# A change to a kernel

A Trainium2 kernel in Tile for eight cores. Each change is traced through the code before it is run; then its result is given, and at the end why.

## The inputs

From the reference program:

~~~python
kernel_name = 'mk_prb_d1_jaxref_r8_4e994b'
_drawn_inputs = setup_float32
def setup_float32(seed: int=0):
    np.random.seed(seed)
    _w = jnp.asarray
    def _L0_attn_setup():
        import jax, jax.numpy as jnp
        import numpy as np
        DIM = 128
        HEADS = 16
        HEAD_DIM = DIM // HEADS
        def get_rope_matrix(seq_len: int, dim: int) -> jnp.ndarray:
            half = dim // 2
            inv_freq = 1.0 / 10000.0 ** (jnp.arange(half, dtype=jnp.float32) / half)
            sinusoid = jnp.arange(seq_len, dtype=jnp.float32)[:, None] * inv_freq[None, :]
            return jnp.concatenate([jnp.cos(sinusoid), jnp.sin(sinusoid)], axis=-1)
        key = jax.random.key(0)
        ks = jax.random.split(key, 6)
        B, T, D = (2, 256, DIM)
        scale = 1.0 / np.sqrt(D)
        return {'x': jax.random.normal(ks[0], (B, T, D), dtype=jnp.float32), 'Wq': jax.random.normal(ks[1], (D, D), dtype=jnp.float32) * scale, 'Wk': jax.random.normal(ks[2], (D, D), dtype=jnp.float32) * scale, 'Wv': jax.random.normal(ks[3], (D, D), dtype=jnp.float32) * scale, 'Wo': jax.random.normal(ks[4], (D, D), dtype=jnp.float32) * scale, 'bo': jax.random.normal(ks[5], (D,), dtype=jnp.float32) * 0.01}
    _L0_attn_in = _L0_attn_setup()
    def _L0_ffn_setup():
        import jax, jax.numpy as jnp
        import numpy as np
        NUM_GEMMS = 8
        HIDDEN = 128
        INTER = 512
        key = jax.random.key(0)
        k_x, k_w1, k_b1, k_w2, k_b2 = jax.random.split(key, 5)
        x = jax.random.normal(k_x, (8, 256, HIDDEN), dtype=jnp.float32)
        s1 = 1.0 / np.sqrt(HIDDEN)
        s2 = 1.0 / np.sqrt(INTER)
        W1 = jax.random.uniform(k_w1, (NUM_GEMMS, INTER, HIDDEN), jnp.float32, -s1, s1)
        b1 = jax.random.uniform(k_b1, (NUM_GEMMS, INTER), jnp.float32, -s1, s1)
        W2 = jax.random.uniform(k_w2, (NUM_GEMMS, HIDDEN, INTER), jnp.float32, -s2, s2)
        b2 = jax.random.uniform(k_b2, (NUM_GEMMS, HIDDEN), jnp.float32, -s2, s2)
        return {'x': x, 'W1': W1, 'b1': b1, 'W2': W2, 'b2': b2}
    _L0_ffn_in = _L0_ffn_setup()
    _d = {'L0_attn_x': _L0_attn_in['x'], 'L0_attn_Wq': _L0_attn_in['Wq'], 'L0_attn_Wk': _L0_attn_in['Wk'], 'L0_attn_Wv': _L0_attn_in['Wv'], 'L0_attn_Wo': _L0_attn_in['Wo'], 'L0_attn_bo': _L0_attn_in['bo'], 'L0_ffn_W1': _L0_ffn_in['W1'], 'L0_ffn_b1': _L0_ffn_in['b1'], 'L0_ffn_W2': _L0_ffn_in['W2'], 'L0_ffn_b2': _L0_ffn_in['b2']}
    _x0 = _d['L0_attn_x']
    _d['L0_attn_x'] = jax.random.normal(jax.random.fold_in(jax.random.key(0), 1), (8, 512, 128), dtype=_x0.dtype)
    del _x0
    return _d
def setup_float32(seed=0):
    import zlib
    import numpy as np
    out = dict(_drawn_inputs(seed))
    spreads = {}
    factors = {'L0_attn_bo': 64.0,
     'L0_ffn_W1': 5.414,
     'L0_ffn_b1': 8.0,
     'L0_ffn_W2': 5.129,
     'L0_ffn_b2': 64.0}
    for name, (base, spread) in spreads.items():
        noise = np.random.default_rng([zlib.crc32(name.encode()), seed]).standard_normal(out[name].shape)
        drawn = base * np.exp(spread * noise) if base else spread * noise
        out[name] = jnp.asarray(drawn.astype(out[name].dtype))
    for name, factor in factors.items():
        out[name] = (out[name] * factor).astype(out[name].dtype)
    return out
def setup_inputs():
    return {k: jnp.asarray(v).astype(jnp.bfloat16) for k, v in setup_float32(0).items()}
~~~

## The kernel

This version passes the check below.

~~~python
import numpy as np
import concourse.bass as bass
import concourse.tile as tile
from concourse import mybir
from concourse.libnrt import ArmIdentity
from concourse.kernels.custom_comms.operand import get_peer_info
ALL = ("core_a", "core_b", "hbm")
T, D, H, HD, C = 512, 128, 16, 8, 4
EPS = 1e-5
BLOCKS = ((0, 0, 128), (2, 0, 96), (2, 96, 128))
GROUP = list(range(8))
SAFE = 35.0
def input_shard_spec():
    return {
        "L0_attn_x": (ALL, None, None),
        "L0_ffn_W1": (ALL, None, None),
        "L0_ffn_b1": (ALL, None),
        "L0_ffn_W2": (ALL, None, None),
        "L0_ffn_b2": (ALL, None),
    }
def _rope_gram():
    import ml_dtypes
    half = HD // 2
    inv = (1.0 / 10000.0 ** (np.arange(half, dtype=np.float32) / half)).astype(np.float32)
    ang = np.arange(T, dtype=np.float32)[:, None] * inv[None, :]
    r = np.concatenate([np.cos(ang), np.sin(ang)], axis=-1).astype(np.float64)
    g = np.kron(np.eye(H), r.T @ r)
    hi = g.astype(ml_dtypes.bfloat16)
    lo = (g - hi.astype(np.float64)).astype(ml_dtypes.bfloat16)
    return np.concatenate([hi, lo], axis=1)
def _send_to_rank0(tc, cc, sem, sent, every, y, last):
    pa_of = {ArmIdentity(k, n=128).logical: ArmIdentity(k, n=128).pa for k in range(128)}
    for arm in tc.SwitchCoreId([mybir.EngineType.Pool], n=128):
        rank = arm.logical % 8
        root = arm.logical - rank
        if rank:
            to = get_peer_info(arm.pa, pa_of[root])
            cc.remote_dma(
                every[:, rank - 1], y, remote_sem=sem, pid=to.peer_pid, routing_id=to.peer_routing_id,
                dma_engine_mask=to.peer_dma_mask, local_sem=sent,
            )
            cc.wait_inc(sent, bin(to.peer_dma_mask).count("1"), acquire_for_writing=[y], block_collective=last)
        else:
            cc.wait_entry_barrier(synchronizes=[every])
            inc = sum(bin(get_peer_info(pa_of[root + r], arm.pa).peer_dma_mask).count("1") for r in range(1, 8))
            cc.wait_inc(sem, inc, acquire=[every])
def kernel(tc, ins, outs):
    nc = tc.nc
    bf, f32 = mybir.dt.bfloat16, mybir.dt.float32
    ACT = mybir.ActivationFunctionType
    ALU = mybir.AluOpType
    ET = mybir.EngineType
    AX = mybir.AxisListType
    V = nc.vector
    x = ins["L0_attn_x"][0, :, :].rearrange("(p c) d -> p c d", c=C)
    out = outs[0]
    gram = nc.inline_tensor(_rope_gram(), name="rope_gram")
    scale = 1.0 / float(np.sqrt(np.float32(HD)))
    with tc.sbuf_pool(name="sb", bufs=1) as sb, tc.psum_pool(name="ps", bufs=3) as ps, tc.psum_pool(
        name="b0", bufs=1
    ) as pb0, tc.psum_pool(name="b1", bufs=1) as pb1:
        def keep(shape, name, dt=bf):
            return sb.tile(shape, dt, name=name)
        x_sb = keep([128, C, D], "x_sb")
        ident = keep([128, 128], "ident")
        cen = keep([128, 128], "cen")
        zero = keep([128, 128], "zero")
        wqkv = keep([128, 3, D], "wqkv")
        wc = keep([128, 3, D], "wc")
        slot0 = keep([128, 4, 4, HD], "slot0")
        gr = keep([128, 2, D], "gr")
        wo = keep([128, D], "wo")
        w1 = keep([128, 4, D], "w1")
        w2 = keep([128, 512], "w2")
        b1 = keep([128, 4], "b1")
        brow = keep([1, 2, D], "brow")
        every = [keep([128, 7, 2 * D], f"every{i}") for i in range(len(BLOCKS))]
        vpad = keep([128, C, 4, 4, 4, HD], "vpad")
        onesp = keep([128, 4, 4, HD], "onesp")
        ones = keep([128, 128], "ones")
        mask = keep([128, 4], "mask", f32)
        heads = keep([128, 32], "heads")
        xT = keep([128, 256], "xT")
        rstdb = keep([128, 2], "rstdb")
        lnv = keep([128, 2], "lnv", f32)
        half = keep([128, 2], "half", f32)
        kraw = keep([128, 256], "kraw", f32)
        qraw = keep([128, 2, 256], "qraw", f32)
        epst = keep([128, 1], "epst", f32)
        xn = keep([128, C, D], "xn")
        st = keep([128, C, 6], "st", f32)
        mv = keep([128, C, 2], "mv", f32)
        rstd = keep([128, C], "rstd", f32)
        xnT = keep([128, T], "xnT")
        kT = keep([128, T], "kT")
        qT = keep([128, T], "qT")
        qm = keep([128, 4, T], "qm")
        wo2 = keep([128, D], "wo2")
        wf = keep([128, D], "wf")
        bias = keep([128, D], "bias")
        row0 = keep([128, 128], "row0")
        w2T = keep([128, 4, D], "w2T")
        base = keep([128, C, D], "base", f32)
        sq = keep([128, 2, T], "sq")
        top = keep([64, 1], "top")
        row = keep([1, 64], "row", f32)
        worst = keep([1, 1], "worst", f32)
        flag = keep([1, 1], "flag", mybir.dt.int32)
        nc.scalar.preload_act_table_set("natural_log_exp_and_others")
        nc.sync.dma_start(out=x_sb[:, 0:2], in_=x[:, 0:2])
        nc.sync.dma_start(out=wqkv[:, 0, :], in_=ins["L0_attn_Wk"][:, :])
        nc.sync.dma_start(out=wqkv[:, 1, :], in_=ins["L0_attn_Wq"][:, :])
        nc.sync.dma_start(out=x_sb[:, 2:4], in_=x[:, 2:4])
        nc.sync.dma_start(out=wqkv[:, 2, :], in_=ins["L0_attn_Wv"][:, :])
        for c in range(0, 4, 2):
            nc.sync.dma_start(out=w2[:, c * 128 : (c + 2) * 128], in_=ins["L0_ffn_W2"][0, :, c * 128 : (c + 2) * 128])
        for c in range(4):
            nc.sync.dma_start(out=w1[:, c, :], in_=ins["L0_ffn_W1"][0, c * 128 : (c + 1) * 128, :])
        for i in range(2):
            nc.sync.dma_start(out=gr[:, i, :], in_=gram[:, i * D : (i + 1) * D])
        nc.sync.dma_start(out=wo[:], in_=ins["L0_attn_Wo"][:, :])
        with nc.allow_non_contiguous_dma(reason="512 bias values, once"):
            nc.sync.dma_start(out=b1[:], in_=ins["L0_ffn_b1"][0, :].rearrange("(c p) -> p c", p=128))
        nc.sync.dma_start(out=brow[:, 0, :], in_=ins["L0_ffn_b2"][:, :])
        nc.sync.dma_start(out=brow[:, 1, :], in_=ins["L0_attn_bo"][:].rearrange("(o d) -> o d", o=1))
        rank = nc.sync.partition_id()
        with tc.manual_schedule(engines={ET.Pool}):
            nc.gpsimd.memset(ident[:], 0.0)
            nc.gpsimd.affine_select(
                out=ident[:], in_=ident[:], compare_op=ALU.not_equal, fill=1.0, base=0, pattern=[[-1, 128]],
                channel_multiplier=1,
            )
            nc.gpsimd.memset(vpad[:, 0:2], 0.0)
        with tc.collective(
            replica_groups=[GROUP], shared_outs=[e[:] for e in every], sems=len(BLOCKS) + 1
        ) as cc, tc.manual_schedule(engines={ET.PE, ET.Activation, ET.DVE}):
            V.memset(zero[:], 0.0)
            V.memset(half[:], -0.5)
            V.memset(epst[:], EPS)
            V.memset(ones[:], 1.0)
            V.memset(onesp[:], 0.0)
            for s in range(4):
                V.memset(onesp[:, s, s, :], 1.0)
            V.memset(heads[:], 0.0)
            V.memset(bias[:], 0.0)
            V.memset(row0[:], 0.0)
            V.memset(row0[0:1, :], 1.0)
            V.memset(slot0[:], 0.0)
            V.memset(slot0[:, :, 0, :], 1.0)
            V.tensor_reduce(
                out=mask[:], in_=ident[:].rearrange("p (j s d) -> p s j d", j=4, s=4), axis=AX.XY, op=ALU.add
            )
            with nc.allow_low_precision("0 and 1"):
                V.tensor_reduce(out=heads[:, 0:H], in_=ident[:].rearrange("p (h d) -> p h d", h=H), axis=AX.X, op=ALU.add)
            V.tensor_scalar(out=cen[:], in0=ident[:], scalar1=-1.0 / D, scalar2=None, op0=ALU.add)
            warm = ps.tile([128, 2, 512], f32, tag="s", name="warm")
            def spin(k, n=128):
                for _ in range(k):
                    nc.tensor.matmul(warm[:, 0, 0:n], zero[:], zero[:, 0:n], start=True, stop=True)
            def hs(hf):
                return slice(hf * 256, hf * 256 + 256)
            def cs2(hf):
                return (2 * hf, 2 * hf + 1)
            def stats(hf):
                for c in cs2(hf):
                    V.bn_stats(out=st[:, c, :], in_=x_sb[:, c, :])
                for c in cs2(hf):
                    V.bn_aggr(out=mv[:, c, :], in_=st[:, c, :])
            def to_rstd(hf):
                c = slice(2 * hf, 2 * hf + 2)
                if hf == 0:
                    nc.scalar.activation(lnv[:], mv[:, c, 1], ACT.Ln, bias=epst[:])
                    nc.scalar.activation(rstdb[:], lnv[:], ACT.Exp, scale=-0.5)
                    nc.scalar.activation(rstd[:, c], lnv[:], ACT.Exp, scale=-0.5)
                else:
                    nc.gpsimd.tensor_scalar(out=rstd[:, c], in0=mv[:, c, 1], scalar1=EPS, scalar2=None, op0=ALU.add)
                    nc.gpsimd.tensor_tensor(out=rstd[:, c], in0=rstd[:, c], in1=half[:], op=ALU.pow)
            def norm(hf):
                for c in cs2(hf):
                    V.tensor_scalar(
                        out=xn[:, c, :], in0=x_sb[:, c, :], scalar1=mv[:, c, 0:1], scalar2=rstd[:, c : c + 1],
                        op0=ALU.subtract, op1=ALU.mult,
                    )
            def put_mask(hf, s):
                V.tensor_scalar(
                    out=qm[:, s, hs(hf)], in0=qT[:, hs(hf)], scalar1=mask[:, s : s + 1], scalar2=None, op0=ALU.mult
                )
            spin(17)
            xT_ps = pb0.tile([128, 256], bf, tag="b0", name="xT_ps")
            for c in range(2):
                nc.tensor.transpose(xT_ps[:, c * 128 : (c + 1) * 128], x_sb[:, c, :], ident[:])
            nc.scalar.copy(xT[:], xT_ps[:])
            stats(0)
            to_rstd(0)
            spin(1)
            for i, (pool, tag) in enumerate(((pb1, "b1"), (ps, "s"))):
                wc_ps = pool.tile([128, D], f32, tag=tag, name="wc_ps")
                nc.tensor.matmul(wc_ps[:], cen[:], wqkv[:, i, :], start=True, stop=True)
                if i == 0:
                    V.tensor_copy(wc[:, 0, :], wc_ps[:])
                else:
                    V.tensor_tensor(
                        out=wc[:, 1, :], in0=wc_ps[:], in1=slot0[:].rearrange("p j s d -> p (j s d)"), op=ALU.mult
                    )
                    V.tensor_copy(wc[:, 2, :], wc_ps[:])
                spin(1)
            kraw_ps = pb0.tile([128, 256], f32, tag="b0", name="kraw_ps")
            q0raw_ps = ps.tile([128, 256], f32, tag="s", name="q0raw_ps")
            rb = pb1.tile([128, 256], f32, tag="b1", name="rb")
            nc.tensor.matmul(kraw_ps[:], wc[:, 0, :], xT[:], start=True, stop=True)
            nc.scalar.copy(kraw[:], kraw_ps[:])
            for c in range(2):
                nc.tensor.matmul(
                    rb[:, c * 128 : (c + 1) * 128], rstdb[:, c : c + 1].broadcast_to([128, 128]), ident[:], start=True,
                    stop=True,
                )
            nc.tensor.matmul(q0raw_ps[:], wc[:, 1, :], xT[:], start=True, stop=True)
            nc.scalar.copy(qraw[:, 0, :], q0raw_ps[:])
            spin(2)
            qraw_ps = pb0.tile([128, 256], f32, tag="b0", name="qraw_ps")
            nc.tensor.matmul(qraw_ps[:], wc[:, 2, :], xT[:], start=True, stop=True)
            nc.scalar.copy(qraw[:, 1, :], qraw_ps[:])
            V.tensor_tensor(out=kT[:, 0:256], in0=kraw[:], in1=rb[:], op=ALU.mult)
            V.tensor_tensor(out=qm[:, 0, 0:256], in0=qraw[:, 0, :], in1=rb[:], op=ALU.mult)
            norm(0)
            V.tensor_tensor(out=qT[:, 0:256], in0=qraw[:, 1, :], in1=rb[:], op=ALU.mult)
            spin(4)
            def bank(shape, dt, name):
                return pb1.tile(shape, dt, tag="b1", name=name)
            def transp(t, hf):
                for i, c in enumerate(cs2(hf)):
                    nc.tensor.transpose(t[:, i * 128 : (i + 1) * 128], xn[:, c, :], ident[:])
            def projv(v_ps, hf):
                for i, c in enumerate(cs2(hf)):
                    nc.tensor.matmul(
                        v_ps[:, i].rearrange("p j s d -> p (j s d)"), xnT[:, c * 128 : (c + 1) * 128],
                        wqkv[:, 2, :], start=True, stop=True,
                    )
            def putv(v_ps, hf):
                for s in range(4):
                    V.tensor_copy(vpad[:, 2 * hf : 2 * hf + 2, :, s, s, :], v_ps[:, :, :, s, :])
            def step_x0():
                put_mask(0, 1)
                stats(1)
                to_rstd(1)
                t = bank([128, 256], bf, "xnT0_ps")
                transp(t, 0)
                V.tensor_copy(xnT[:, 0:256], t[:])
                put_mask(0, 2)
                put_mask(0, 3)
            def step_v0():
                v_ps = bank([128, 2, 4, 4, HD], f32, "v0_ps")
                projv(v_ps, 0)
                putv(v_ps, 0)
                norm(1)
                V.memset(vpad[:, 2:4], 0.0)
            def step_x1():
                t = bank([128, 768], bf, "xnT1_ps")
                transp(t, 1)
                for c in range(4):
                    nc.tensor.transpose(t[:, 256 + c * 128 : 384 + c * 128], w2[:, c * 128 : (c + 1) * 128], ident[:])
                V.tensor_copy(xnT[:, 256:512], t[:, 0:256])
                V.tensor_copy(w2T[:].rearrange("p c d -> p (c d)"), t[:, 256:768])
            def step_qk1():
                qk1 = bank([128, 2, 256], f32, "qk1")
                for i in range(2):
                    nc.tensor.matmul(qk1[:, i, :], wqkv[:, i, :], xnT[:, 256:512], start=True, stop=True)
                V.tensor_copy(kT[:, 256:512], qk1[:, 0, :])
                V.tensor_copy(qT[:, 256:512], qk1[:, 1, :])
            def step_v1():
                t = bank([128, 4, D], f32, "v1_ps")
                v_ps = t[:, 0:2].rearrange("p c (j s d) -> p c j s d", j=4, s=4)
                projv(v_ps, 1)
                nc.tensor.matmul(t[:, 2, :], gr[:, 0, :], wo[:], start=True, stop=False)
                nc.tensor.matmul(t[:, 2, :], gr[:, 1, :], wo[:], start=False, stop=True)
                for c in range(4):
                    nc.tensor.matmul(t[:, 3, :], w1[:, c, :], w2T[:, c, :], start=(c == 0), stop=(c == 3))
                putv(v_ps, 1)
                V.tensor_copy(wo2[:], t[:, 2, :])
                V.tensor_copy(wf[:], t[:, 3, :])
                for i, m in enumerate((kT, qT)):
                    V.tensor_tensor(out=sq[:, i, :], in0=m[:], in1=m[:], op=ALU.mult)
            def step_norms():
                n2 = bank([64, T], f32, "n2")
                for i in range(2):
                    nc.tensor.matmul(
                        n2[32 * i : 32 * i + 32, :], heads[:], sq[:, i, :], start=True, stop=True,
                        tile_position=(0, 32 * i), skip_group_check=True,
                    )
                with nc.allow_low_precision("a bound"):
                    V.tensor_reduce(out=top[:], in_=n2[:], axis=AX.X, op=ALU.max)
                for s in range(4):
                    put_mask(1, s)
            def step_flag():
                t = bank([1, 256], f32, "flag_ps")
                bT = t[:, 128:160].bitcast(bf)
                nc.tensor.transpose(bT, top[:], ident[0:64, 0:64])
                for c in range(4):
                    nc.tensor.matmul(t[:, 0:D], b1[:, c : c + 1], w2T[:, c, :], start=(c == 0), stop=False)
                for i in range(2):
                    nc.tensor.matmul(t[:, 0:D], ones[0:1, 0:1], brow[:, i, :], start=False, stop=(i == 1))
                V.tensor_copy(row[:], bT)
                V.tensor_copy(bias[0:1, :], t[:, 0:D])
                V.tensor_tensor(out=row[:, 0:32], in0=row[:, 0:32], in1=row[:, 32:64], op=ALU.mult)
                V.tensor_reduce(out=worst[:], in_=row[:, 0:32], axis=AX.X, op=ALU.max)
                V.tensor_scalar(
                    out=flag[:], in0=worst[:], scalar1=(SAFE / scale) ** 2, scalar2=None, op0=ALU.is_le
                )
            def step_ffn():
                f_ps = bank([128, C, D], f32, "f_ps")
                for c in range(C):
                    nc.tensor.matmul(f_ps[:, c, :], xnT[:, c * 128 : (c + 1) * 128], wf[:], start=True, stop=False)
                    nc.tensor.matmul(f_ps[:, c, :], row0[:], bias[:], start=False, stop=True)
                V.tensor_tensor(out=base[:], in0=f_ps[:], in1=x_sb[:], op=ALU.add)
            def safe_attention():
                avb = keep([128, T], "avb")
                vn = keep([128, C, 128], "vn")
                hm = keep([128, H], "hm", f32)
                av = keep([128, T], "av", f32)
                V.tensor_copy(hm[:], heads[:, 0:H])
                for c in range(C):
                    for s in range(4):
                        V.tensor_copy(
                            vn[:, c].rearrange("p (j s d) -> p j s d", j=4, s=4)[:, :, s, :], vpad[:, c, :, s, s, :]
                        )
                V.memset(av[:], 0.0)
                with tc.For_i(0, H, 1) as h:
                    qh = keep([128, T], "qh")
                    V.tensor_scalar(out=qh[:], in0=qT[:], scalar1=hm[:, bass.ds(h, 1)], scalar2=None, op0=ALU.mult)
                    o = ps.tile([128, T], f32, tag="s", name="o_ps")
                    for c in range(C):
                        cols = slice(c * 128, (c + 1) * 128)
                        sp = pb1.tile([128, T], f32, tag="b1", name="row_ps")
                        nc.tensor.matmul(sp[:], qh[:, cols], kT[:], start=True, stop=True)
                        nmx = sb.tile([128, 1], f32, tag="nmx", bufs=2, name="nmx")
                        rs = sb.tile([128, 1], f32, tag="rs", bufs=2, name="rs")
                        pr = sb.tile([128, T], bf, tag="pr", bufs=2, name="pr")
                        V.tensor_reduce(out=nmx[:], in_=sp[:], axis=AX.X, op=ALU.max)
                        V.tensor_scalar(out=nmx[:], in0=nmx[:], scalar1=-scale, scalar2=None, op0=ALU.mult)
                        nc.scalar.activation(pr[:], sp[:], ACT.Exp, bias=nmx[:], scale=scale, accum_out=rs[:])
                        V.reciprocal(rs[:], rs[:])
                        V.tensor_scalar(out=pr[:], in0=pr[:], scalar1=rs[:], scalar2=None, op0=ALU.mult)
                        tp = pb1.tile([128, C, 128], bf, tag="b1", name="tp_ps")
                        prT = sb.tile([128, C, 128], bf, tag="prT", bufs=2, name="prT")
                        for m in range(C):
                            nc.tensor.transpose(tp[:, m, :], pr[:, m * 128 : (m + 1) * 128], ident[:])
                        V.tensor_copy(prT[:], tp[:])
                        for m in range(C):
                            nc.tensor.matmul(o[:, cols], vn[:, m, :], prT[:, m, :], start=(m == 0), stop=(m == C - 1))
                    V.scalar_tensor_tensor(
                        out=av[:], in0=o[:], scalar=hm[:, bass.ds(h, 1)], in1=av[:], op0=ALU.mult, op1=ALU.add
                    )
                V.tensor_copy(avb[:], av[:])
                yp = pb1.tile([128, C, D], f32, tag="b1", name="ysafe_ps")
                for c in range(C):
                    nc.tensor.matmul(yp[:, c, :], avb[:, c * 128 : (c + 1) * 128], wo2[:], start=True, stop=True)
                V.tensor_tensor(out=base[:], in0=yp[:], in1=base[:], op=ALU.add)
                for b, y in ys.items():
                    bc, p0, p1 = BLOCKS[b]
                    nc.gpsimd.tensor_copy(y[p0:p1], base[p0:p1, bc : bc + 2, :])
                bc, p0, p1 = BLOCKS[-1]
                V.tensor_copy(yps[0][p0:p1, :], base[p0:p1, bc + 1, :])
                V.memset(accs[len(BLOCKS) - 1][:, 0, :], 0.0)
                V.memset(accs[len(BLOCKS) - 1][:, 1, :], 1.0)
            def width(b):
                return 2 * (BLOCKS[b][2] - BLOCKS[b][1])
            groups = []
            for b in range(len(BLOCKS)):
                per = 512 // width(b)
                if per < C:
                    todo = [(s, c) for c0 in range(0, C, per) for s in range(4) for c in range(c0, c0 + per)]
                else:
                    k = per // C
                    todo = [(s, c) for s0 in range(0, 4, k) for c in range(C) for s in range(s0, s0 + k)]
                for i in range(0, len(todo), per):
                    groups.append((b, todo[i : i + per], i == 0, i + per == len(todo)))
            accs, yps, ys = {}, [], {}
            def scores(g, spins):
                b, sc, _, _ = g
                bc, p0, p1 = BLOCKS[b]
                n = len(sc) * width(b)
                banks = [ps.tile([128, 2, 512], f32, tag="s", name="sps") for _ in range(2)]
                tiles = [t[:, :, 0:n].rearrange("p j (i n) -> p j i n", i=len(sc)) for t in banks]
                for _ in range(spins):
                    nc.tensor.matmul(
                        banks[0][:, 0, 0:128], zero[:], zero[:], start=True, stop=True, skip_group_check=True
                    )
                runs = [(i, s, c) for i, (s, c) in enumerate(sc) if i == 0 or c != sc[i - 1][1]]
                k = len(sc) // len(runs)
                for jp in range(2):
                    for i, s, c in runs:
                        for jj in range(2):
                            j = 2 * jp + jj
                            q = qm[32 * j : 32 * j + 32, s : s + k, bc * 128 : bc * 128 + 256]
                            nc.tensor.matmul(
                                tiles[jp][:, jj, i : i + k, :].rearrange("p s (c q) -> p s c q", c=2),
                                kT[32 * j : 32 * j + 32, c * 128 : (c + 1) * 128],
                                q.rearrange("p s (c q) -> p s c q", c=2)[:, :, :, p0:p1],
                                start=True, stop=True, tile_position=(32 * j, 0),
                            )
                return tiles
            def exps(g, tiles, cut=None):
                pts = []
                for jp, t in enumerate(tiles):
                    pt = sb.tile(list(t.shape), bf, tag="pt", bufs=6, name="pt")
                    k = t.shape[2]
                    for i, e in ((0, cut), (cut, k)) if cut and jp == 1 else ((0, k),):
                        nc.scalar.activation(pt[:, :, i:e], t[:, :, i:e], ACT.Exp, scale=scale)
                    pts.append(pt)
                return pts
            def pv(g, pts):
                b, sc, first, last = g
                n = width(b)
                tail = b == len(BLOCKS) - 1
                if b not in accs:
                    pool, tag = (pb0, "b0") if b % 2 == 0 else (pb1, "b1")
                    extra = D if tail else 0
                    whole = pool.tile([128, 2 * n + extra], f32, tag=tag, name="acc")
                    accs[b] = whole[:, 0 : 2 * n].rearrange("p (k n) -> p k n", k=2)
                    if extra:
                        yps.append(whole[:, 2 * n :])
                        ahead(b, 1, yps[0])
                acc = accs[b]
                for js in ((0, 1), (2, 3)) if tail else (range(4),):
                    for i, (s, c) in enumerate(sc):
                        for kind in range(2):
                            for j in js:
                                lhsT = vpad[:, c, j, s] if kind == 0 else onesp[:, s]
                                nc.tensor.matmul(
                                    acc[32 * j : 32 * j + 32, kind, :],
                                    lhsT.rearrange("p q d -> p (q d)"),
                                    pts[j // 2][:, j % 2, i, :],
                                    start=first and i == 0 and kind == 0 and not (tail and j == 3),
                                    stop=last and i == len(sc) - 1,
                                    skip_group_check=True,
                                    tile_position=(0, 32 * j),
                                )
            def ahead(b, c, yp):
                bc, p0, p1 = BLOCKS[b]
                rows = slice((bc + c) * 128 + p0, (bc + c) * 128 + p1)
                terms = (
                    (xnT[:, rows], wf[:]), (row0[:, p0:p1], bias[:]), (ident[:, p0:p1], x_sb[:, bc + c, :]),
                )
                for k, (lhsT, rhs) in enumerate(terms):
                    nc.tensor.matmul(
                        yp[p0:p1, :], lhsT, rhs, start=(k == 0), stop=False, skip_group_check=True,
                        tile_position=(0, p0),
                    )
            def epilogue(b):
                bc, p0, p1 = BLOCKS[b]
                w = p1 - p0
                n = 2 * w
                last = b == len(BLOCKS) - 1
                acc = accs[b]
                rt = keep([128, n], f"rt{b}", f32)
                onT = keep([128, n], f"onT{b}")
                if last:
                    lt = keep([128, n], "lt", f32)
                    nc.scalar.activation(lt[:], acc[:, 1, :], ACT.Ln)
                    nc.scalar.activation(rt[:], lt[:], ACT.Exp, scale=-1.0)
                else:
                    V.reciprocal(rt[:], acc[:, 1, :])
                V.tensor_tensor(out=onT[:], in0=acc[:, 0, :], in1=rt[:], op=ALU.mult)
                def rest():
                    y = ys[b] = keep([128, 2, D], f"y{b}")
                    if last:
                        whole = ps.tile([128, 1, D], f32, tag="s", name="y0_ps")
                    else:
                        whole = (pb0 if b % 2 == 0 else pb1).tile([128, 2, D], f32, tag=f"b{b % 2}", name="y_ps")
                    for c in range(2):
                        summed = last and c == 1
                        yp = yps[0] if summed else whole[:, c, :]
                        nc.tensor.matmul(
                            yp[p0:p1, :], onT[:, c * w : (c + 1) * w], wo2[:], start=not summed, stop=True,
                            skip_group_check=True, tile_position=(0, p0),
                        )
                    if last:
                        V.tensor_tensor(out=y[p0:p1, 0, :], in0=whole[p0:p1, 0, :], in1=base[p0:p1, bc, :], op=ALU.add)
                        nc.scalar.copy(y[p0:p1, 1, :], yps[0][p0:p1, :])
                    else:
                        V.tensor_tensor(out=y[p0:p1], in0=whole[p0:p1], in1=base[p0:p1, bc : bc + 2, :], op=ALU.add)
                return rest
            def ship(b):
                bc, p0, p1 = BLOCKS[b]
                yf = ys[b][p0:p1].rearrange("p c d -> p (c d)")
                box = every[b]
                _send_to_rank0(tc, cc, cc.sems[b], cc.sems[-1], box[p0:p1], yf, b == len(BLOCKS) - 1)
                dst = out[:, :, :].rearrange("r (p c) d -> p r (c d)", c=C)[p0:p1, :, bc * D : (bc + 2) * D]
                with tc.If(rank == 0):
                    nc.sync.dma_start(out=dst[:, 0, :], in_=yf)
                    nc.sync.dma_start(out=dst[:, 1:8, :], in_=box[p0:p1])
            steps = [step_x0, step_v0, step_x1, step_qk1, step_v1, step_norms, step_flag, None, step_ffn]
            prev = None
            later = {}
            safe = None
            for gi, g in enumerate(groups):
                tiles = scores(g, (0, 8, 0, 0, 0, 0, 0, 0)[gi] if gi < 8 else 1)
                pts = exps(g, tiles, 6 if gi == len(groups) - 1 else None)
                if gi == 7:
                    safe = nc.values_load(flag[0:1, 0:1], min_val=0, max_val=1)
                for f in later.pop(gi, []) + [f for f in steps[gi : gi + 1] if f]:
                    f()
                if prev is not None:
                    pv(*prev)
                    if prev[0][0] == len(BLOCKS) - 1 and prev[0][2]:
                        held()
                    if prev[0][3]:
                        held = epilogue(prev[0][0])
                        if prev[0][0] == 0:
                            later.setdefault(gi + 3, []).append(held)
                prev = (g, pts)
            pv(*prev)
            with tc.If(safe == 0):
                safe_attention()
            for b in range(len(BLOCKS) - 1):
                ship(b)
            epilogue(len(BLOCKS) - 1)()
            ship(len(BLOCKS) - 1)
~~~

## The check

Each version is built for the chip and then run in the instruction-level simulator with its race detector on. The run must end, and the outputs must be finite and agree with the reference within bounds. A version can fail by a data race, a semaphore race, a deadlock, NaN or inf, wrong values, a read of memory that it has not written, or a refusal by the build. The simulator fills memory that was never written with NaN and refuses most reads of bytes that still belong to an earlier tile. Tile gives a tile its slot at its first write; tiles of one tag take their slots in the order in which the code first writes them, while other ready work may be reordered; a deadlock over slots is found when the kernel is built.

## Change 1, to the kernel above

~~~diff
--- before.py
+++ after.py
@@ -375,11 +375,35 @@
                 for i in range(0, len(todo), per):
                     groups.append((b, todo[i : i + per], i == 0, i + per == len(todo)))
             accs, yps, ys = {}, [], {}
+            def scores_by_entry(g, banks):
+                b, sc, _, _ = g
+                bc, p0, p1 = BLOCKS[b]
+                tiles = [t[:].rearrange("p j (h e n) -> p j h e n", h=2, e=4) for t in banks]
+                for k, t in enumerate(tiles):
+                    for h in range(2):
+                        if h:
+                            nc.tensor.matmul(
+                                banks[k][:, 0, 256:384], zero[:], zero[:], start=True, stop=True, skip_group_check=True
+                            )
+                        for e in range(0, 4, 2):
+                            s, c = sc[4 * k + e]
+                            for jj in range(2):
+                                r = 32 * (2 * h + jj)
+                                q = qm[r : r + 32, s : s + 2, bc * 128 : bc * 128 + 256]
+                                nc.tensor.matmul(
+                                    t[:, jj, h, e : e + 2, :].rearrange("p s (c q) -> p s c q", c=2),
+                                    kT[r : r + 32, c * 128 : (c + 1) * 128],
+                                    q.rearrange("p s (c q) -> p s c q", c=2)[:, :, :, p0:p1],
+                                    start=True, stop=True, tile_position=(r, 0),
+                                )
+                return tiles
             def scores(g, spins):
                 b, sc, _, _ = g
                 bc, p0, p1 = BLOCKS[b]
                 n = len(sc) * width(b)
                 banks = [ps.tile([128, 2, 512], f32, tag="s", name="sps") for _ in range(2)]
+                if b == len(BLOCKS) - 1:
+                    return scores_by_entry(g, banks)
                 tiles = [t[:, :, 0:n].rearrange("p j (i n) -> p j i n", i=len(sc)) for t in banks]
                 for _ in range(spins):
                     nc.tensor.matmul(
@@ -401,11 +425,13 @@
                 return tiles
             def exps(g, tiles, cut=None):
                 pts = []
-                for jp, t in enumerate(tiles):
+                for k, t in enumerate(tiles):
                     pt = sb.tile(list(t.shape), bf, tag="pt", bufs=6, name="pt")
-                    k = t.shape[2]
-                    for i, e in ((0, cut), (cut, k)) if cut and jp == 1 else ((0, k),):
-                        nc.scalar.activation(pt[:, :, i:e], t[:, :, i:e], ACT.Exp, scale=scale)
+                    if cut and k == 1:
+                        for e in (slice(0, cut), slice(cut, 4)):
+                            nc.scalar.activation(pt[:, :, :, e], t[:, :, :, e], ACT.Exp, scale=scale)
+                    else:
+                        nc.scalar.activation(pt[:], t, ACT.Exp, scale=scale)
                     pts.append(pt)
                 return pts
             def pv(g, pts):
@@ -421,20 +447,20 @@
                         yps.append(whole[:, 2 * n :])
                         ahead(b, 1, yps[0])
                 acc = accs[b]
-                for js in ((0, 1), (2, 3)) if tail else (range(4),):
-                    for i, (s, c) in enumerate(sc):
-                        for kind in range(2):
-                            for j in js:
-                                lhsT = vpad[:, c, j, s] if kind == 0 else onesp[:, s]
-                                nc.tensor.matmul(
-                                    acc[32 * j : 32 * j + 32, kind, :],
-                                    lhsT.rearrange("p q d -> p (q d)"),
-                                    pts[j // 2][:, j % 2, i, :],
-                                    start=first and i == 0 and kind == 0 and not (tail and j == 3),
-                                    stop=last and i == len(sc) - 1,
-                                    skip_group_check=True,
-                                    tile_position=(0, 32 * j),
-                                )
+                for i, (s, c) in enumerate(sc):
+                    for kind in range(2):
+                        for j in range(4):
+                            lhsT = vpad[:, c, j, s] if kind == 0 else onesp[:, s]
+                            pt = pts[i // 4][:, j % 2, j // 2, i % 4, :] if tail else pts[j // 2][:, j % 2, i, :]
+                            nc.tensor.matmul(
+                                acc[32 * j : 32 * j + 32, kind, :],
+                                lhsT.rearrange("p q d -> p (q d)"),
+                                pt,
+                                start=first and i == 0 and kind == 0 and not (tail and j == 3),
+                                stop=last and i == len(sc) - 1,
+                                skip_group_check=True,
+                                tile_position=(0, 32 * j),
+                            )
             def ahead(b, c, yp):
                 bc, p0, p1 = BLOCKS[b]
                 rows = slice((bc + c) * 128 + p0, (bc + c) * 128 + p1)
@@ -495,7 +521,7 @@
             safe = None
             for gi, g in enumerate(groups):
                 tiles = scores(g, (0, 8, 0, 0, 0, 0, 0, 0)[gi] if gi < 8 else 1)
-                pts = exps(g, tiles, 6 if gi == len(groups) - 1 else None)
+                pts = exps(g, tiles, 3 if gi == len(groups) - 1 else None)
                 if gi == 7:
                     safe = nc.values_load(flag[0:1, 0:1], min_val=0, max_val=1)
                 for f in later.pop(gi, []) + [f for f in steps[gi : gi + 1] if f]:
~~~

### Trace

1. Hunks in the diff's order.
 - Hunk 1 adds `scores_by_entry`. For the tail block each `ps` tile (tag "s", two PSUM banks) now holds four entries of all four `j`, in the layout `p j h e n`. A 128-column zero matmul stands before the `h=1` half.
 - Hunk 1 also makes `scores` return early for the tail, after the two `ps.tile` calls, so the tail loses its spin.
 - Hunk 2 changes `exps`: a whole-tile Exp, or for tile 1 of the last group two Exps cut along `e`. The `pt` shape follows the tile.
 - Hunk 3 changes `pv`: one loop over i, kind, j for every block, and a tail index into `pts`.
 - Hunk 4 changes the cut from 6 to 3.

2. Group shapes. Widths are 256, 192 and 64, so `per` is 2, 2 and 8. Blocks 0 and 1 give 8 groups each. The tail has `k = 8 // 4 = 2`, so `todo` runs s0, then c, then s: (0,0),(1,0),(0,1),(1,1),(0,2),(1,2),(0,3),(1,3), then the same with s=2,3. That makes two groups, gi 16 and 17, and 18 in all. The rearrangement needs 2·4·64 = 512 columns, which matches `[128, 2, 512]`.

3. Does each pair `e, e+1` share its c and have consecutive s? For k=0, e=0, `sc[0]` = (0,0), and `s : s + 2` covers (0,0),(1,0). For k=0, e=2, `sc[2]` = (0,1). For k=1, e=2 in group 17, `sc[6]` = (2,3), covering s=2,3 at c=3. The output `t[:, jj, h, e:e+2, :]` is [128,2,64], seen as 2×2×32. The moving slice is 256 wide (columns 256 to 511), split into 2×128 and cut at 96:128, which is also 2×2×32. Shapes and contents agree.

4. Which bank does each row tile write? The old code used `tiles[jp][:, jj]` with row tile `32 * j`, j = 2·jp+jj, so each row tile had its own bank. Now r = 32·(2h+jj), and bank (k, jj) is written by two row tiles: bank (0,0) by r=0 and later r=64, bank (0,1) by r=32 and later r=96. The Trainium skill's PSUM page says that writes from different row tiles into one bank × quadrant collide if simultaneous, and that software has to order them. This is the serious question in the change.

5. PE order for k=0:
 - h=0: (r0, bank 0), (r32, bank 1), (r0, bank 0), (r32, bank 1).
 - Then `banks[k][:, 0, 256:384], zero[:], zero[:]`, K=128, which occupies all four row groups.
 - h=1: (r64, bank 0), (r96, bank 1), twice.
 
 The zero matmul uses rows 0–31 and 32–63, so it cannot stream alongside the r=0 or r=32 work. It also uses rows 64–127, so r=64 and r=96 cannot stream until its 128 columns have passed those rows. The TensorE page adds that matmuls start and complete in program order. Two concurrent row tiles can therefore not meet in one bank across that line.

6. The zero matmul writes only bank (k,0). Is bank (k,1), going from r=32 to r=96, left open? The separation comes from occupying the array rows, not from the destination bank, so both jj are separated. A check that asked for an intervening write in the same bank would disagree, and the printed lines do not show how the race detector decides this. Some risk stays here.

7. Can the zero matmul itself collide with r=0 work in bank (k,0)? They overlap in rows 0–31, so they cannot run side by side. The old spin already put a full-array matmul into `banks[0][:, 0, 0:128]` directly before an r=0 matmul in that bank.

8. Other neighbours. Tile 0's h=1 work (r64, r96) is followed by tile 1's h=0 work (r0, r32), in two other banks of another slot. Tile 1's h=1 work is followed by K=128 `pv` matmuls. The first tail matmul follows K=128 `pv` work of group 14. A reused slot also waits for the Exp that read its former tile. No unseparated pair of row tiles shares a bank.

9. Does the zero result damage any score? Columns 256:384 of jj=0 are h=1, e=0..1. The first h=1 matmul, e=0, jj=0, covers exactly those 128 columns with `start=True` and overwrites. Its start clears bits, not data, so the neighbouring finished scores stay. All 512 columns of each bank are written: h 2 × two pairs × 128.

10. `exps`. For ordinary blocks `activation(pt[:], t)` covers the same range as `0:k`. For the tail, `pt` is [128,2,2,4,64], 1024 bf16, the same size as before under tag "pt". With cut 3, slices 0:3 and 3:4 of `e` cover all four entries. The four free dims j,h,e,n merge to at most two: j with h, and e with n. Nothing in `pt` stays unwritten.

11. `pv` tail indices. Entry i sits in tile `i // 4` at e = `i % 4`; j sits at jj = `j % 2`, h = `j // 2`, the inverse of j = 2h+jj. For i=7, j=3 this is `pts[1][:, 1, 1, 3, :]`, [128,64], matching `acc[96:128, kind, :]` with n=64.

12. Does the new j order disturb accumulation? In quadrants 0, 1 and 2, i=0, kind=0 has start; kind=1 then finds clear bits and overwrites; later matmuls add. Quadrant 3 has no start, but `ahead(b, 1, yps[0])` ran earlier in the same call with `start=(k == 0)` on partitions 96–127 of that bank. Quadrants are independent, and `yp` lives only in quadrant 3. For blocks 0 and 1 the old `js` was already `range(4)`, so their order is unchanged.

13. Slots and deadlock. Each tail group still takes two "s" tiles, tile 0 written first; 3 slots × 2 banks plus b0 and b1 make 8. `pv` for group 17 waits on Exps already issued on Activation, and those wait on scores issued earlier on PE. The removed tail spin wrote only filler that scores overwrote, so no value or wait depended on it.

14. Weighing. Indices, coverage and start flags all close. The riskiest access is r=96 into bank (k,1) after r=32, separated by the K=128 `zero` matmul issued under `if h:`. The remaining doubt is whether the race detector credits that separation for the jj=1 bank; if not, a PSUM conflict would be first. The forecast is a pass.

Verdict before the run: it passes the check (chance of passing: 80 in 100).

### Result

The version failed with a data race.

~~~text
concourse.bass_interp.WorkerRaceCondition: Worker process crashed during simulation: 1 (exit code 1), 2 (exit code 1), 3 (exit code 1), 4 (exit code 1), 5 (exit code 1), 6 (exit code 1), 7 (exit code 1), 8 (exit code 1)
Worker 1 raised bass_rust.PsumBankConflict: PSUM bank conflict (core 0): PE WRITE(sps_856) and the earlier PE WRITE(sps_856) both use PSUM bank 0, partitions 0-31, and nothing orders them: the earlier instruction is PE instruction #922 and engine PE is only synchronized with PE instructions through #834. PSUM collision: two Tensor Engine matmuls from different row tiles (stationary operands at SBUF partitions 0 and 64, tiling mode 32x128) write the same PSUM bank quadrant (partitions 0-127 and 0-127) without ordering. The PE array runs different row tiles of one tiling mode concurrently; on tr [cut]
Prior Instruction I-860 :  PE Matmult out=[dt.float32@sps_856_set+128:[[1024, 128], [1, 128]]] in=[dt.bfloat16@qm_141_set+352:[[2048, 32], [512, 2], [128, 2], [1, 32]], dt.bfloat16@kT_139_set+128:[[512, 32], [1, 128]]] start_tensor_calc=True stop_tensor_calc=True tile_size=(32, 128) tile_position=(0, 0) ldweights=False  layer=timed_kernel
Current Instruction I-863 :  PE Matmult out=[dt.float32@sps_856_set+256:[[1024, 128], [1, 128]]] in=[dt.bfloat16@qm_141_set+131424:[[2048, 32], [512, 2], [128, 2], [1, 32]], dt.bfloat16@kT_139_set+32768:[[512, 32], [1, 128]]] start_tensor_calc=True stop_tensor_calc=True tile_size=(32, 128) tile_position=(64, 0) ldweights=False  layer=timed_kernel
Prior Instruction Traceback:
File "kernel.py", line 523, in kernel
tiles = scores(g, (0, 8, 0, 0, 0, 0, 0, 0)[gi] if gi < 8 else 1)
File "kernel.py", line 406, in scores
return scores_by_entry(g, banks)
File "kernel.py", line 393, in scores_by_entry
nc.tensor.matmul(
~~~

## Trying a fix

The message names two score writes of one `sps` tile in bank 0. I-860 is `h=0, e=2, jj=0`, row tile 0, `kT` offset 128; I-863 is `h=1, e=0, jj=0`, row tile 64, output offset 256. The earlier one is PE instruction #922, while PE is synchronized only through #834. The text is cut after "on tr". `r = 32 * (2 * h + jj)` sends two row tiles to each bank, and the `zero[:]` matmul under `if h:` does not count as ordering for the detector. The `jj=1` bank (32, then 96) and tile `k=1` have the same slip. A repair must put a completion wait or an explicit drain between the halves. Four row tiles cannot have separate banks in a two-bank tile, so an Exp of the first half goes between.

~~~diff
--- before.py
+++ after.py
@@ -380,10 +380,9 @@
                 bc, p0, p1 = BLOCKS[b]
                 tiles = [t[:].rearrange("p j (h e n) -> p j h e n", h=2, e=4) for t in banks]
+                pairs = []
                 for k, t in enumerate(tiles):
+                    pt = sb.tile(list(t.shape), bf, tag="pt", bufs=6, name="pt")
+                    pairs.append((pt, t))
                     for h in range(2):
-                        if h:
-                            nc.tensor.matmul(
-                                banks[k][:, 0, 256:384], zero[:], zero[:], start=True, stop=True, skip_group_check=True
-                            )
                         for e in range(0, 4, 2):
                             s, c = sc[4 * k + e]
@@ -397,5 +396,7 @@
                                     start=True, stop=True, tile_position=(r, 0),
                                 )
-                return tiles
+                        if h == 0:
+                            nc.scalar.activation(pt[:, :, 0], t[:, :, 0], ACT.Exp, scale=scale)
+                return pairs
             def scores(g, spins):
                 b, sc, _, _ = g
@@ -427,9 +428,10 @@
                 pts = []
                 for k, t in enumerate(tiles):
-                    pt = sb.tile(list(t.shape), bf, tag="pt", bufs=6, name="pt")
-                    if cut and k == 1:
-                        for e in (slice(0, cut), slice(cut, 4)):
-                            nc.scalar.activation(pt[:, :, :, e], t[:, :, :, e], ACT.Exp, scale=scale)
+                    if isinstance(t, tuple):
+                        pt, t = t
+                        for e in (slice(0, cut), slice(cut, 4)) if cut and k == 1 else (slice(0, 4),):
+                            nc.scalar.activation(pt[:, :, 1, e], t[:, :, 1, e], ACT.Exp, scale=scale)
                     else:
+                        pt = sb.tile(list(t.shape), bf, tag="pt", bufs=6, name="pt")
                         nc.scalar.activation(pt[:], t, ACT.Exp, scale=scale)
                     pts.append(pt)
~~~

The Exp of `h=0` reads both banks after their first row tiles finish, and the `h=1` matmuls must wait for that read, because Tile serializes two engines on one bank of a tensor. That closes both `jj` in both tiles. The new risk is a PE wait on Activation inside `scores`. Six `pt` slots cover three groups, and `pv` for the group three back is already issued, so no circle forms. The remaining doubt is the bank-level wait for disjoint columns. Chance of passing: 85 in 100.

The patched version passed the check.

The pass bears out the cause and the bank-level wait for both banks of both tiles; the patched version was not run on a chip. The patch cures the fault: an Activation read now separates the row tiles. It gives up the whole-tile Exp in the tail, and the `h=1` matmuls now wait for the Exp of `h=0`. "A repair must put a completion wait or an explicit drain between the halves" holds for this layout; one row tile per bank needs neither.

## Why change 1 failed

The deciding rule is in the message, and the Trainium skill's PSUM page agrees: different row tiles may not access one bank at the same time, and software must order them. Before the change, `tiles[jp][:, jj, i : i + k, :]` with `32 * j`, j = 2·jp+jj, gave each bank one row tile within a group, and a reused slot waited for the Exp that read it. The skill states real collisions between row tiles. Whether an intervening full-array matmul prevents them on a chip is not shown here, so chip harm is unclear.

The trace in hindsight. Step 4 found the right hazard, and step 5 closed it wrongly: "Two concurrent row tiles can therefore not meet in one bank across that line." It took a K=128 matmul on the same queue for the ordering that step 4 had asked of software, and the detector did not accept it.

Step 6 then placed the remaining doubt on bank (k,1). The reported pair is in the bank that the zero matmul itself writes, so a write in the same bank did not help either. The jj=1 pair was open to the same fault, but no run reported it alone; the patched version orders both pairs.

Step 6's "so both jj are separated", step 8's "No unseparated pair of row tiles shares a bank" and step 14's ranking rest on step 5.

The code showed it: the change puts h, and so a second row tile, into the same bank, with no cross-engine wait between.

To carry over. When a change re-lays score tiles, list which row tiles (`tile_position` rows) write each PSUM bank and quadrant. Two row tiles of one tiling mode that write the same bank and quadrant need an ordering by a completed wait or an explicit drain, and a filler matmul on the same queue was not accepted as one here.
